# A change to a kernel

A Trainium2 kernel in raw Bass. Each change is traced through the code before it is run; then its result is given, and at the end why.

## The inputs

From the reference program:

~~~python
kernel_name = 'mk_xattn_ffn_d1_seqx_r4_0b0915'
~~~

The reference program's inputs, by name, type and shape:

~~~text
x: float32 [16, 128, 256]
ctx_1024: float32 [16, 128, 256]
L0_xattn_Wq: float32 [256, 256]
L0_xattn_bq: float32 [256]
L0_xattn_Wk: float32 [256, 256]
L0_xattn_bk: float32 [256]
L0_xattn_Wv: float32 [256, 256]
L0_xattn_bv: float32 [256]
L0_xattn_Wp: float32 [256, 256]
L0_xattn_bp: float32 [256]
L0_ffn_w_fc: float32 [1024, 256]
L0_ffn_b_fc: float32 [1024]
L0_ffn_w_proj: float32 [256, 1024]
L0_ffn_b_proj: float32 [256]
~~~

## The kernel

This version passes the check below. Parts that the changes do not touch are left out, as marked.

~~~python
from contextlib import ExitStack
import concourse.bass as bass
from concourse import mybir
B, S, E = 16, 128, 256
NH, HD = 16, 16
HID, BLK, MBITS = 1024, 32, 3
P = 128
RPH = S // NH
NJ = E // HD
NPAIR = B // 2
PT = 2 * S
KC = E // P
EPS = 1e-5
BIG = 1e30
SCALE = HD ** -0.5
TINY = 2.0 ** -126
MAGIC = 1.5 * 2.0 ** (23 - MBITS)
TERMS = [(0, 0), (0, 1), (0, 2), (1, 0), (1, 1), (2, 0)]
NT = len(TERMS)
GROUPS = 2 * 4
def build_program(nc, x, ctx, Wq, bq, Wk, bk, Wv, bv, Wp, bp, w_fc, b_fc, w_proj, b_proj, out):
    f32, bf16, i32 = mybir.dt.float32, mybir.dt.bfloat16, mybir.dt.int32
    ALU, ACT, AX = mybir.AluOpType, mybir.ActivationFunctionType, mybir.AxisListType
    x_v = x.rearrange("b s e -> s b e")
    ctx_v = ctx.rearrange("b s e -> s b e")
    out_v = out.rearrange("b s e -> s b e")
    es = ExitStack()
    with es:
        def sb(name, shape, dt=f32):
            return es.enter_context(nc.sbuf_tensor(name, shape, dt))
        def sem(name):
            return es.enter_context(nc.semaphore(name))
# ... lines 33 to 57 left out
        BP, BF, BO, BN = 0, E, E + HID, 2 * E + HID
# ... lines 59 to 71 left out
        X = sb("X", [P, B, E])
        XQ = sb("XQ", [P, B, E], bf16)
        cbuf = [sb(f"cbuf{n}", [P, 2, E]) for n in range(2)]
        st1 = sb("st1", [P, 2, 6])
        mv1 = sb("mv1", [P, 2, 2])
# ... lines 77 to 84 left out
        q_mem = [sb(f"q_mem{n}", [P, NJ * PT], bf16) for n in range(2)]
        k_mem = [sb(f"k_mem{n}", [P, NJ * PT], bf16) for n in range(2)]
        QS = [m[0:NT * HD, :] for m in q_mem]
        KS = [m[0:NT * HD, :] for m in k_mem]
        w_rows = q_mem[1][:, :].bitcast(f32)[:, 0:3 * KC * E].rearrange("p (t c e) -> p t c e", t=3, c=KC)
        wp_rows = k_mem[1][:, :].bitcast(f32)[:, 0:KC * E].rearrange("p (a e) -> p a e", a=KC)
        wp_perm = k_mem[1][:, :].bitcast(f32)[:, KC * E:2 * KC * E].rearrange("p (a c m) -> p a c m", a=KC, c=KC)
        VS = [sb(f"VS{n}", [3 * HD, NJ * PT], bf16) for n in range(2)]
        V1 = sb("V1", [P, 2, NH, 2 * HD])
        negm = sb("negm", [P, 2, 4], bf16)
        prob = sb("prob", [P, 2, 4, P])
        oT = sb("oT", [P, NJ, 2, 4, RPH])
        oden = [sb(f"oden{n}", [P, KC, 2, P]) for n in range(2)]
        lden = sb("lden", [P, KC * 2 * P])
        rden = sb("rden", [P, KC * 2 * P])
        off1 = lden
        nout = sb("nout", [P, KC * 2 * P])
        onrm = sb("onrm", [P, KC, 2, P])
        st2 = sb("st2", [P, 2, 6])
        mv2 = sb("mv2", [P, 2, 2])
        ve2 = sb("ve2", [P, 2])
        rs2 = sb("rs2", [P, 2])
        xn2 = sb("xn2", [P, 2, E])
        xr2 = sb("xr2", [P, 2, E])
        x_amax = sb("x_amax", [P, 2 * E // BLK])
        x_exp = sb("x_exp", [P, 2 * E // BLK])
        x_mag = sb("x_mag", [P, 2 * E // BLK])
        xqT = [sb(f"xqT{n}", [P, KC, P], bf16) for n in range(2)]
        hid = [m[:, :].bitcast(f32)[:, 0:HID] for m in q_mem]
        hrn = [m[:, :].bitcast(f32)[:, HID:2 * HID] for m in q_mem]
        hq = [m[:, 0:HID] for m in k_mem]
        h_amax = sb("h_amax", [P, HID // BLK])
        h_exp = sb("h_exp", [P, HID // BLK])
        h_mag = [sb(f"h_mag{n}", [P, HID // BLK]) for n in range(2)]
        hqT = [m[:, HID:2 * HID].rearrange("p (a t) -> p a t", t=P) for m in k_mem]
        res = [m[:, 0:E] for m in full[0:2]]
        bank = [es.enter_context(nc.psum_tensor(f"bank{n}", [P, 512], f32)) for n in range(8)]
        score_b, probT_b, proj_b = bank[0:2], bank[2:4], bank[5:7]
        misc_b, out_b = bank[4], bank[7]
        names = """x0_in x_in c_in wq_in wk_in wv_in wp_in bias_in brow_in fc_in pj_in
            iota perm_set row_cast col_cast row_bits consts wT_in wT_out wp_permuted b_step b_parts ones_set
            bn1 ag1 eps1 pow1 xn_ready tx_done tx_copied tc_done tc_copied
            proj_done proj_copied part0 rest1 part1 part2 q_stacked k_stacked v_stacked
            s_done max_done st_done exp_done av_done v_done v_copied
            o_copied o_moved lden_done rden_done newton onrm_done y_done y_copied
            bn2 ag2 eps2 pow2 xn2_done amax2 exp2 mag2 round2 xq_done
            w_amax_done w_exp_done w_mag_done w_round fc_ready wtr_done wtr_copied
            tq_done tq_copied f1_done gelu_done h_amax_done h_exp_done h_mag_done h_round hq_done
            th_done th_copied f2_done res_done stored0 stored1""".split()
        sm = {n: sem(n) for n in names}
        def quant_exp(eng, dst, src):
            return eng.tensor_scalar(dst.bitcast(i32), src.bitcast(i32), 0x7F800000, None, ALU.bitwise_and)
        def quant_mag(eng, dst, src):
            return eng.tensor_scalar(dst, src, TINY, MAGIC, ALU.max, ALU.mult)
        def apart():
            nc.vector.memset(tick[:, :], 0.0)
        def blocks(ap):
            return ap.rearrange("p (k b) -> p k b", b=BLK)
        def spread(ap, n):
            return ap.unsqueeze(2).to_broadcast([P, n, BLK])
        def head_cols(b, h):
            first = b * NH + h
            return slice(first, first + 2 * NH * (P - 1) + 1, 2 * NH)
        def y_bank(p):
            return out_b if type(p) is int and p == NPAIR - 1 else misc_b
        def c_bank(p):
            return out_b if type(p) is int and p == 0 else misc_b
        block = es.enter_context(nc.Block())
        def steps(eng, step):
            step(0, 0, True, False)
            with eng.Fori(1, NPAIR - 2, 2) as i:
                step(i, 1, False, False)
                step(i + 1, 0, False, False)
            step(NPAIR - 1, 1, False, True)
        def tiles(eng, tile):
            tile(0, 0, True, False)
            tile(1, 1, False, False)
            tile(2, 0, False, False)
            tile(3, 1, False, False)
            with eng.Fori(4, B - 3, 2) as t:
                tile(t, 0, False, False)
                tile(t + 1, 1, False, False)
            tile(B - 2, 0, False, False)
            tile(B - 1, 1, False, True)
        @block.sync
        def _(sp):
            for t, (W, arrived) in enumerate(((Wk, sm["wk_in"]), (Wq, sm["wq_in"]), (Wv, sm["wv_in"]))):
                for c in range(KC):
                    sp.dma_start(w_rows[:, t, c, :],
                                 W.rearrange("(j c d) e -> c d j e", c=KC, d=HD)[c]).then_inc(arrived, 16)
            with nc.allow_non_contiguous_dma(reason="biases, one element per partition"):
                for t, bb in enumerate((bk, bq, bv)):
                    for c in range(KC):
                        sp.dma_start(bias[:, t, c:c + 1],
                                     bb.rearrange("(j c d o) -> c d j o", c=KC, d=HD, o=1)[c]).then_inc(sm["bias_in"], 16)
            sp.dma_start(wp_rows[:, :, :], Wp.rearrange("(a p) e -> p a e", p=P)).then_inc(sm["wp_in"], 16)
            for bb, at, w in ((bp, BP, E), (b_fc, BF, HID), (b_proj, BO, E)):
                sp.dma_start(brow[:, at:at + w], bb.rearrange("(o n) -> o n", o=1)).then_inc(sm["brow_in"], 16)
            stacks = (KS, QS, VS)
            stacked = (sm["k_stacked"], sm["q_stacked"], sm["v_stacked"])
            use = [[[n for n, (_, b) in enumerate(TERMS) if b == m] for m in range(3)],
                   [[n for n, (a, _) in enumerate(TERMS) if a == m] for m in range(3)],
                   [[0], [1], [2]]]
            def stack(p, par):
                for t in range(3):
                    for m, made in enumerate((sm["part0"], sm["part1"], sm["part2"])):
                        sp.wait_ge(made, 3 * p + t + 1)
                        for n in use[t][m]:
                            sp.dma_start(stacks[t][par][HD * n:HD * n + HD, :], part[t][m][:, :])\
                              .then_inc(stacked[t], 16)
            stack(0, 0)
            sp.dma_start(fc_rows[:, :, :], w_fc.rearrange("(a p) e -> p a e", p=P)).then_inc(sm["fc_in"], 16)
            sp.dma_start(pj_rows[:, :, :], w_proj.rearrange("(a p) e -> p a e", p=P)).then_inc(sm["pj_in"], 16)
            def step(i, par, first, last):
                if not last:
                    if not first:
                        sp.wait_ge(sm["st_done"], GROUPS * i)
                    stack(i + 1, 1 - par)
                sp.wait_ge(sm["o_copied"], 2 * i + 2)
                sp.wait_ge(sm["onrm_done"], i)
                for g in range(4):
                    for n in range(2):
                        lo = 32 * g + HD * n
                        sp.dma_start(oden[n][:, :, :, 32 * g:32 * g + 32].rearrange("p c b x -> p (c b) x"),
                                     oT[lo:lo + HD, :, :, :, :].rearrange("p j b k r -> p (j b k r)"))\
                          .then_inc(sm["o_moved"], 16)
            steps(sp, step)
            def tile(t, par, first, last):
                sp.wait_ge(sm["res_done"], t + 1)
                sp.dma_start(out_v[:, bass.ds(t, 1), :], res[par]).then_inc(sm[f"stored{par}"], 16)
            tiles(sp, tile)
            for par in range(2):
                sp.wait_ge(sm[f"stored{par}"], 8 * B)
        @block.scalar
        def _(act):
            act.dma_start(X[:, 0:2, :], x_v[:, 0:2, :]).then_inc(sm["x0_in"], 16)
            act.dma_start(cbuf[0][:, :, :], ctx_v[:, 0:2, :]).then_inc(sm["c_in"], 16)
            def copy_proj(p, t):
                act.wait_ge(sm["proj_done"], 3 * p + t + 1)
                if type(p) is not int or p:
                    act.wait_ge(sm["part1"], 3 * p + t - 2)
                for c in range(KC):
                    ins = nc.scalar.activation(full[t][:, c * PT:(c + 1) * PT],
                                               proj_b[t % 2][:, c * PT:(c + 1) * PT],
                                               ACT.Identity, bias=bias[:, t, c:c + 1])
                ins.then_inc(sm["proj_copied"], 1)
            def copy_tx(p):
                act.wait_ge(sm["tx_done"], p + 1)
                if type(p) is not int or p:
                    act.wait_ge(sm["proj_done"], 3 * p - 1)
                nc.scalar.copy(xnT[:, :, :].rearrange("p k t -> p (k t)"), misc_b[:, :]).then_inc(sm["tx_copied"], 1)
            def copy_tc(p):
                act.wait_ge(sm["tc_done"], p + 1)
                if type(p) is not int or p:
                    act.wait_ge(sm["proj_done"], 3 * p)
                nc.scalar.copy(cT[:, :, :].rearrange("p k t -> p (k t)"), c_bank(p)[:, :]).then_inc(sm["tc_copied"], 1)
            def copy_v(i):
                act.wait_ge(sm["v_done"], i + 1)
                if type(i) is not int or i:
                    act.wait_ge(sm["av_done"], GROUPS * i)
                nc.scalar.copy(V1[:, :, :, 0:HD].rearrange("p b h d -> p (b h) d"),
                              misc_b[:, :].rearrange("p (h d) -> p h d", d=HD)).then_inc(sm["v_copied"], 1)
            nc.scalar.preload_act_table_set("natural_log_exp_and_others")
            copy_tc(0)
            for n in range(3):
                if n == 1:
                    copy_tx(0)
                act.wait_ge(sm["wT_in"], n + 1)
                nc.scalar.copy(wT[:, n, :, :, :].rearrange("p k c m -> p (k c m)"), bank[n][:, :])\
                    .then_inc(sm["wT_out"], 1)
            act.dma_start(X[:, 2:B, :], x_v[:, 2:B, :]).then_inc(sm["x_in"], 16)
            act.wait_ge(sm["bias_in"], 16 * 6)
            for t in range(3):
                copy_proj(0, t)
            def exps(i, k):
                act.wait_ge(sm["st_done"], GROUPS * i + k + 1)
                if k >= 2 or type(i) is not int or i:
                    act.wait_ge(sm["av_done"], GROUPS * i + k - 1)
                nc.scalar.activation(prob[:, k % 2, :, :].rearrange("p g t -> p (g t)"), probT_b[k % 2][:, :],
                                     ACT.Exp, scale=SCALE).then_inc(sm["exp_done"], 1)
            def invert(p):
                act.wait_ge(sm["o_moved"], 128 * p + 128)
                nc.scalar.activation(lden[:, :], oden[1][:, :, :, :].rearrange("p c b t -> p (c b t)"),
                                     ACT.Ln).then_inc(sm["lden_done"], 1)
                act.wait_ge(sm["lden_done"], p + 1)
                nc.scalar.activation(rden[:, :], lden[:, :], ACT.Exp, scale=-1.0).then_inc(sm["rden_done"], 1)
            def copy_out(i, b):
                act.wait_ge(sm["av_done"], GROUPS * i + 4 * b + 4)
                if b == 0:
                    act.wait_ge(sm["o_moved"], 128 * i)
                nc.scalar.copy(oT[:, :, b, :, :],
                               out_b[:, :].rearrange("p (k j r) -> p j k r", j=NJ, r=RPH))\
                    .then_inc(sm["o_copied"], 1)
            def step(i, par, first, last):
                if not last:
                    if not first:
                        act.wait_ge(sm["tc_done"], i)
                    act.dma_start(cbuf[1 - par][:, :, :], ctx_v[:, bass.ds(2 * i + 2, 2), :])\
                       .then_inc(sm["c_in"], 16)
                exps(i, 0)
                if not last:
                    copy_tc(i + 1)
                exps(i, 1)
                if not last:
                    copy_proj(i + 1, 0)
                    copy_tx(i + 1)
                copy_v(i)
                exps(i, 2)
                if not first:
                    invert(i - 1)
                if not last:
                    copy_proj(i + 1, 1)
                exps(i, 3)
                exps(i, 4)
                copy_out(i, 0)
                if not last:
                    copy_proj(i + 1, 2)
                for k in range(5, GROUPS):
                    exps(i, k)
                copy_out(i, 1)
            steps(act, step)
            def gelu(t, par):
                for n in range(2):
                    act.wait_ge(sm["f1_done"], 2 * t + n + 1)
                    if type(t) is not int or t >= 2:
                        act.wait_ge(sm["h_round"], t - 1)
                    nc.scalar.activation(hid[par][:, 512 * n:512 * n + 512], bank[2 * par + n][:, :],
                                         ACT.Gelu).then_inc(sm["gelu_done"], 1)
            gelu(0, 0)
            def copy_th(t, par):
                act.wait_ge(sm["th_done"], t + 1)
                if type(t) is not int or t >= 2:
                    act.wait_ge(sm["f2_done"], t - 1)
                nc.scalar.copy(hqT[par][:, :, :].rearrange("p a t -> p (a t)"),
                               bank[5][:, :].bitcast(bf16)).then_inc(sm["th_copied"], 1)
            def tile(t, par, first, last):
                if not last:
                    gelu(t + 1, 1 - par)
                if not first:
                    copy_th(t - 1, 1 - par)
            tiles(act, tile)
            copy_th(B - 1, 1)
        @block.gpsimd
        def _(pool):
            nc.gpsimd.iota(col_i[:, :], pattern=[[1, P]], base=0, channel_multiplier=0).then_inc(sm["iota"], 1)
            nc.gpsimd.iota(colt_i[:, :], pattern=[[1, NJ], [NJ, RPH]], base=0, channel_multiplier=0).then_inc(sm["iota"], 1)
            nc.gpsimd.iota(colp_i[:, :], pattern=[[1, RPH], [RPH, NH]], base=0, channel_multiplier=0).then_inc(sm["iota"], 1)
            nc.gpsimd.iota(row_i[:, :], pattern=[[0, 1]], base=0, channel_multiplier=1).then_inc(sm["iota"], 1)
            nc.gpsimd.memset(neg_half[:, :], -0.5).then_inc(sm["ones_set"], 1)
            nc.gpsimd.memset(V1[:, :, :, :], 1.0).then_inc(sm["ones_set"], 1)
            nc.gpsimd.memset(ones_b[:, :], 1.0).then_inc(sm["ones_set"], 1)
            nc.gpsimd.memset(bpart[:, :], 0.0).then_inc(sm["ones_set"], 1)
            def power1(p):
                pool.wait_ge(sm["eps1"], p + 1)
                nc.gpsimd.tensor_tensor(rs1[:, :], ve1[:, :], neg_half[:, :], ALU.pow).then_inc(sm["pow1"], 1)
            def power2(p):
                pool.wait_ge(sm["eps2"], p + 1)
                nc.gpsimd.tensor_tensor(rs2[:, :], ve2[:, :], neg_half[:, :], ALU.pow).then_inc(sm["pow2"], 1)
            def round_rows(p):
                pool.wait_ge(sm["round2"], p + 1)
                nc.gpsimd.tensor_tensor(XQ[:, bass.ds(2 * p, 2), :].rearrange("p b (k c) -> p (b k) c", c=BLK),
                                        blocks(xr2[:, :, :].rearrange("p b e -> p (b e)")),
                                        spread(x_mag[:, :], 2 * E // BLK), ALU.subtract).then_inc(sm["xq_done"], 1)
            def split(p, t):
                pool.wait_ge(sm["part0"], 3 * p + t + 1)
                nc.gpsimd.tensor_tensor(rest[t][:, :], full[t][:, :], part[t][0][:, :], ALU.subtract)\
                    .then_inc(sm["rest1"], 1)
                nc.gpsimd.tensor_tensor(part[t][1][:, :], full[t][:, :], part[t][0][:, :], ALU.subtract)\
                    .then_inc(sm["part1"], 1)
                pool.wait_ge(sm["rest1"], 3 * p + t + 1)
                pool.wait_ge(sm["part1"], 3 * p + t + 1)
                nc.gpsimd.tensor_tensor(part[t][2][:, :], rest[t][:, :], part[t][1][:, :], ALU.subtract)\
                    .then_inc(sm["part2"], 1)
# ... lines 358 to 360 left out
            split(0, 2)
            def step(i, par, first, last):
                if not last:
                    power1(i + 1)
                    split(i + 1, 0)
                    split(i + 1, 1)
                else:
                    round_off(0, fc_rows, fc_q)
                    round_off(1, pj_rows, pj_q)
                if not first:
                    power2(i - 1)
                if not last:
                    split(i + 1, 2)
                if not first:
                    round_rows(i - 1)
            def round_off(n, rows, dst):
                pool.wait_ge(sm["w_round"], 4 * n + 4)
                nc.gpsimd.tensor_tensor(blocks(dst[:, :, :].rearrange("p a e -> p (a e)")),
                                        blocks(rows[:, :, :].rearrange("p a e -> p (a e)")),
                                        spread(w_mag[n][:, :], HID * KC // BLK), ALU.subtract)\
                    .then_inc(sm["fc_ready"], 1)
            steps(pool, step)
            def tile(t, par, first, last):
                pool.wait_ge(sm["h_round"], t + 1)
                if type(t) is not int or t >= 2:
                    pool.wait_ge(sm["th_done"], t - 1)
                nc.gpsimd.tensor_tensor(blocks(hq[par][:, :]), blocks(hrn[par][:, :]),
                                        spread(h_mag[par][:, :], HID // BLK), ALU.subtract)\
                    .then_inc(sm["hq_done"], 1)
                if type(t) is int and t == 2:
                    power2(NPAIR - 1)
                if type(t) is int and t == 3:
                    round_rows(NPAIR - 1)
            tiles(pool, tile)
        @block.vector
        def _(dve):
            V = nc.vector
# ... lines 398 to 413 left out
            def stats1(p):
                if type(p) is int and p == 0:
                    dve.wait_ge(sm["x0_in"], 16)
                else:
                    dve.wait_ge(sm["x_in"], 16)
                for b in range(2):
                    V.bn_stats(st1[:, b, :], X[:, bass.ds(2 * p + b, 1), :].rearrange("p o e -> p (o e)"))\
                        .then_inc(sm["bn1"], 1)
                dve.wait_ge(sm["bn1"], 2 * p + 2)
# ... lines 423 to 427 left out
            def norm1(p):
                dve.wait_ge(sm["pow1"], p + 1)
                if type(p) is not int or p:
                    dve.wait_ge(sm["tx_done"], p)
                for b in range(2):
                    V.tensor_scalar(xn[:, b, :], X[:, bass.ds(2 * p + b, 1), :].rearrange("p o e -> p (o e)"),
                                    mv1[:, b, 0:1], rs1[:, b:b + 1], ALU.subtract, ALU.mult)\
                        .then_inc(sm["xn_ready"], 1)
            stacked = (sm["k_stacked"], sm["q_stacked"], sm["v_stacked"])
            n_dma = (NT, NT, 3)
            def part_a(p, t):
                dve.wait_ge(sm["proj_copied"], 3 * p + t + 1)
                if type(p) is not int or p:
                    dve.wait_ge(stacked[t], 16 * n_dma[t] * p)
                V.tensor_copy(part[t][0][:, :], full[t][:, :]).then_inc(sm["part0"], 1)
            def split(t):
                dve.wait_ge(sm["part0"], t + 1)
                V.tensor_tensor(part[t][1][:, :], full[t][:, :], part[t][0][:, :], ALU.subtract)\
                    .then_inc(sm["part1"], 1)
                V.tensor_tensor(rest[t][:, :], full[t][:, :], part[t][0][:, :], ALU.subtract)\
                    .then_inc(sm["rest1"], 1)
                dve.wait_ge(sm["rest1"], t + 1)
                V.tensor_tensor(part[t][2][:, :], rest[t][:, :], part[t][1][:, :], ALU.subtract)\
                    .then_inc(sm["part2"], 1)
# ... lines 452 to 470 left out
            part_a(0, 2)
            dve.wait_ge(sm["wp_in"], 16)
            for a in range(KC):
                V.tensor_copy(wp_perm[:, a, :, :].rearrange("p c (d j) -> p c d j", d=HD),
# ... lines 475 to 478 left out
            def split_biases():
                dve.wait_ge(sm["brow_in"], 48)
                V.tensor_copy(bpart[0:1, :], brow[:, :]).then_inc(sm["b_parts"], 1)
                dve.wait_ge(sm["b_parts"], 1)
                V.tensor_tensor(brow_r[:, :], brow[:, :], bpart[0:1, :], ALU.subtract).then_inc(sm["b_parts"], 1)
                dve.wait_ge(sm["b_parts"], 2)
                V.tensor_copy(brow_m[:, :], brow_r[:, :]).then_inc(sm["b_parts"], 1)
                V.tensor_copy(bpart[32:33, :], brow_r[:, :]).then_inc(sm["b_parts"], 1)
                dve.wait_ge(sm["b_parts"], 4)
                V.tensor_tensor(bpart[64:65, :], brow_r[:, :], brow_m[:, :], ALU.subtract).then_inc(sm["b_parts"], 1)
            split_biases()
            def maxes(i, k):
                dve.wait_ge(sm["s_done"], GROUPS * i + k + 1)
                if k >= 2 or type(i) is not int or i:
                    dve.wait_ge(sm["st_done"], GROUPS * i + k - 1)
                V.tensor_reduce(negm[:, k % 2, :], score_b[k % 2][:, :].rearrange("p (g t) -> p g t", g=4),
                                axis=AX.X, op=ALU.max, negate=True).then_inc(sm["max_done"], 1)
            def normalise(p):
                dve.wait_ge(sm["o_moved"], 128 * p + 128)
                dve.wait_ge(sm["rden_done"], p + 1)
                V.tensor_tensor(off1[:, :], oden[1][:, :, :, :].rearrange("p c b t -> p (c b t)"), rden[:, :],
                                ALU.mult).then_inc(sm["newton"], 1)
                V.scalar_tensor_tensor(nout[:, :], oden[0][:, :, :, :].rearrange("p c b t -> p (c b t)"), -1.0,
                                       rden[:, :], ALU.mult, ALU.mult).then_inc(sm["newton"], 1)
                dve.wait_ge(sm["newton"], 2 * p + 2)
                V.scalar_tensor_tensor(onrm[:, :, :, :].rearrange("p c b t -> p (c b t)"), off1[:, :], 2.0,
                                       nout[:, :], ALU.subtract, ALU.mult).then_inc(sm["onrm_done"], 1)
            def normalise_last():
                dve.wait_ge(sm["o_moved"], 128 * NPAIR)
                V.reciprocal(rden[:, :], oden[1][:, :, :, :].rearrange("p c b t -> p (c b t)"))\
                    .then_inc(sm["newton"], 1)
                dve.wait_ge(sm["newton"], 2 * NPAIR - 1)
                dve.wait_ge(sm["y_done"], NPAIR - 1)
                V.tensor_tensor(onrm[:, :, :, :].rearrange("p c b t -> p (c b t)"),
                                oden[0][:, :, :, :].rearrange("p c b t -> p (c b t)"), rden[:, :],
                                ALU.mult).then_inc(sm["onrm_done"], 1)
            def residual(p):
                dve.wait_ge(sm["y_done"], p + 1)
                xp = X[:, bass.ds(2 * p, 2), :].rearrange("p b e -> p (b e)")
                V.tensor_tensor(xp, y_bank(p)[:, :], xp, ALU.add).then_inc(sm["y_copied"], 1)
                dve.wait_ge(sm["y_copied"], p + 1)
                apart()
                for b in range(2):
                    V.bn_stats(st2[:, b, :], X[:, bass.ds(2 * p + b, 1), :].rearrange("p o e -> p (o e)"))\
                        .then_inc(sm["bn2"], 1)
                dve.wait_ge(sm["bn2"], 2 * p + 2)
# ... lines 525 to 529 left out
            def quantise(p):
                dve.wait_ge(sm["pow2"], p + 1)
                for b in range(2):
                    V.tensor_scalar(xn2[:, b, :], X[:, bass.ds(2 * p + b, 1), :].rearrange("p o e -> p (o e)"),
                                    mv2[:, b, 0:1], rs2[:, b:b + 1], ALU.subtract, ALU.mult)\
                        .then_inc(sm["xn2_done"], 1)
                dve.wait_ge(sm["xn2_done"], 2 * p + 2)
                flat = xn2[:, :, :].rearrange("p b e -> p (b e)")
                V.tensor_reduce(x_amax[:, :], blocks(flat), axis=AX.X, op=ALU.max,
                                apply_absolute_value=True).then_inc(sm["amax2"], 1)
                dve.wait_ge(sm["amax2"], p + 1)
                quant_exp(V, x_exp[:, :], x_amax[:, :]).then_inc(sm["exp2"], 1)
                dve.wait_ge(sm["exp2"], p + 1)
                if type(p) is not int or p:
                    dve.wait_ge(sm["xq_done"], p)
                quant_mag(V, x_mag[:, :], x_exp[:, :]).then_inc(sm["mag2"], 1)
# ... lines 546 to 548 left out
            def round_weights(n, q):
                rows, arrived = ((fc_rows, sm["fc_in"]), (pj_rows, sm["pj_in"]))[n]
                dve.wait_ge(arrived, 16)
                u = 4 * n + q
# ... lines 553 to 555 left out
                V.tensor_reduce(w_amax[:, :], blocks(flat), axis=AX.X, op=ALU.max,
                                apply_absolute_value=True).then_inc(sm["w_amax_done"], 1)
                dve.wait_ge(sm["w_amax_done"], u + 1)
                quant_exp(V, w_exp[:, :], w_amax[:, :]).then_inc(sm["w_exp_done"], 1)
# ... lines 560 to 562 left out
                V.tensor_tensor(blocks(flat), blocks(flat), spread(mag, nb), ALU.add)\
                    .then_inc(sm["w_round"], 1)
            def step(i, par, first, last):
                maxes(i, 0)
                maxes(i, 1)
                if not last:
                    stats1(i + 1)
                if first:
                    round_weights(0, 0)
                maxes(i, 2)
                if not last:
                    norm1(i + 1)
                if first:
                    round_weights(0, 1)
                maxes(i, 3)
                if not last:
                    part_a(i + 1, 0)
                maxes(i, 4)
                if not first:
                    normalise(i - 1)
                if not last:
                    part_a(i + 1, 1)
                if first:
                    round_weights(0, 2)
                maxes(i, 5)
                if not first:
                    residual(i - 1)
                if first:
                    round_weights(0, 3)
                    round_weights(1, 0)
                maxes(i, 6)
                if not last:
                    part_a(i + 1, 2)
                if first:
                    round_weights(1, 1)
                    round_weights(1, 2)
                maxes(i, 7)
                if not first:
                    quantise(i - 1)
                else:
                    round_weights(1, 3)
                if last:
                    copy_weights()
            def copy_weights():
                for n in range(4):
                    dve.wait_ge(sm["wtr_done"], n + 1)
                    dst = wfcT if n < 2 else wpjT
                    d = dst[:, :, :].rearrange("p a e -> p (a e)")[:, (n % 2) * HID:(n % 2 + 1) * HID]
                    V.tensor_copy(d, bank[5 + n % 2][:, :].bitcast(bf16)).then_inc(sm["wtr_copied"], 1)
            steps(dve, step)
            def copy_tq(t, par):
                dve.wait_ge(sm["tq_done"], t + 1)
                if type(t) is not int or t >= 2:
                    dve.wait_ge(sm["f1_done"], 2 * t - 2)
                V.tensor_copy(xqT[par][:, :, :].rearrange("p k t -> p (k t)"),
                              bank[4][:, 0:P].bitcast(bf16)).then_inc(sm["tq_copied"], 1)
            copy_tq(0, 0)
            copy_tq(1, 1)
            def tile(t, par, first, last):
                dve.wait_ge(sm["gelu_done"], 2 * t + 2)
                V.tensor_reduce(h_amax[:, :], blocks(hid[par][:, :]), axis=AX.X, op=ALU.max,
                                apply_absolute_value=True).then_inc(sm["h_amax_done"], 1)
                dve.wait_ge(sm["h_amax_done"], t + 1)
                quant_exp(V, h_exp[:, :], h_amax[:, :]).then_inc(sm["h_exp_done"], 1)
                dve.wait_ge(sm["h_exp_done"], t + 1)
                if type(t) is not int or t >= 2:
                    dve.wait_ge(sm["hq_done"], t - 1)
                quant_mag(V, h_mag[par][:, :], h_exp[:, :]).then_inc(sm["h_mag_done"], 1)
                dve.wait_ge(sm["h_mag_done"], t + 1)
                V.tensor_tensor(blocks(hrn[par][:, :]), blocks(hid[par][:, :]),
                                spread(h_mag[par][:, :], HID // BLK), ALU.add).then_inc(sm["h_round"], 1)
                if type(t) is not int or t < B - 2:
                    copy_tq(t + 2, par)
                if type(t) is not int or t >= 2:
                    add_res(t - 2, par)
                elif t == 1:
                    normalise_last()
                if type(t) is int and t == 2:
                    residual(NPAIR - 1)
                if type(t) is int and t == 3:
                    quantise(NPAIR - 1)
            def add_res(t, par):
                dve.wait_ge(sm["f2_done"], t + 1)
                if type(t) is not int or t >= 2:
                    dve.wait_ge(sm[f"stored{par}"], 8 * (t - par))
                V.tensor_tensor(res[par], bank[6 + par][:, 0:E],
                                X[:, bass.ds(t, 1), :].rearrange("p o e -> p (o e)"), ALU.add)\
                    .then_inc(sm["res_done"], 1)
            tiles(dve, tile)
            add_res(B - 2, 0)
            add_res(B - 1, 1)
        @block.tensor
        def _(pe):
            T = nc.tensor
            def trans_x(p):
                pe.wait_ge(sm["xn_ready"], 2 * p + 2)
                if type(p) is not int or p:
                    pe.wait_ge(sm["tc_copied"], p + 1)
                dst = misc_b[:, :].rearrange("p (k r b h) -> p k r b h", k=KC, r=RPH, b=2)
                for b in range(2):
                    for k in range(KC):
                        ins = T.transpose(dst[:, k, :, b, :], xn[:, b, P * k:P * k + P], perm_f[:, :])
                ins.then_inc(sm["tx_done"], 1)
            def trans_c(p, par):
                pe.wait_ge(sm["c_in"], 16 * p + 16)
                dst = c_bank(p)[:, :].rearrange("p (k r b h) -> p k r b h", k=KC, r=RPH, b=2)
                for b in range(2):
                    for k in range(KC):
                        ins = T.transpose(dst[:, k, :, b, :], cbuf[par][:, b, P * k:P * k + P], perm_f[:, :])
                ins.then_inc(sm["tc_done"], 1)
            def project(p, t):
                if t < 2:
                    pe.wait_ge(sm[("tc_copied", "tx_copied")[t]], p + 1)
                if t == 2 or type(p) is not int or p:
                    pe.wait_ge(sm["proj_copied"], 3 * p + (0, -1, 1)[t])
                src = xnT if t == 1 else cT
                for c in range(KC):
                    for k in range(KC):
                        ins = T.matmul(proj_b[t % 2][:, c * PT:(c + 1) * PT], wT[:, t, k, c, :], src[:, k, :],
                                       start=(k == 0), stop=(k == KC - 1))
                ins.then_inc(sm["proj_done"], 1)
            pe.wait_ge(sm["perm_set"], 2)
            trans_c(0, 0)
            for n in range(3):
                pe.wait_ge(sm[("wk_in", "wq_in", "wv_in")[n]], 32)
                for k in range(KC):
                    for c in range(KC):
                        ins = T.transpose(bank[n][:, (KC * k + c) * P:(KC * k + c + 1) * P],
                                          w_rows[:, n, c, P * k:P * k + P], ident_f[:, :])
                ins.then_inc(sm["wT_in"], 1)
                if n == 0:
                    trans_x(0)
            for t in range(3):
                pe.wait_ge(sm["wT_out"], t + 1)
                project(0, t)
            pe.wait_ge(sm["wp_permuted"], 2)
            for c in range(KC):
                for a in range(KC):
                    ins = T.transpose(bank[3][:, (KC * c + a) * P:(KC * c + a + 1) * P],
                                      wp_perm[:, a, c, :], ident_f[:, :])
            ins.then_inc(sm["wT_in"], 1)
            def heads(k):
                return k // 4, [4 * g + k % 4 for g in range(4)]
            def scores(i, k, par):
                if k >= 2 or type(i) is not int or i:
                    pe.wait_ge(sm["max_done"], GROUPS * i + k - 1)
                b, hs = heads(k)
                T.matmul(score_b[k % 2][:, :], ident_b[:, :], mask_q[:, :, :].rearrange("p g t -> p (g t)"),
                         start=True, stop=False)
                for g, h in enumerate(hs):
                    ins = T.matmul(score_b[k % 2][:, g * P:(g + 1) * P], QS[par][:, head_cols(b, h)],
                                   KS[par][:, head_cols(b, h)], start=False, stop=(g == 3))
                ins.then_inc(sm["s_done"], 1)
            def scores_t(i, k, par):
                if k >= 2 or type(i) is not int or i:
                    pe.wait_ge(sm["exp_done"], GROUPS * i + k - 1)
                b, hs = heads(k)
                T.matmul(probT_b[k % 2][:, :], ident_b[:, :], mask_k[:, :, :].rearrange("p g t -> p (g t)"),
                         start=True, stop=False)
                for g, h in enumerate(hs):
                    T.matmul(probT_b[k % 2][:, g * P:(g + 1) * P], KS[par][:, head_cols(b, h)],
                             QS[par][:, head_cols(b, h)], start=False, stop=False)
                pe.wait_ge(sm["max_done"], GROUPS * i + k + 1)
                for g in range(4):
                    ins = T.matmul(probT_b[k % 2][:, g * P:(g + 1) * P],
                                   negm[:, k % 2, g:g + 1].to_broadcast([P, P]), ident_b[:, :],
                                   start=False, stop=(g == 3))
                ins.then_inc(sm["st_done"], 1)
            def values(i, par):
                pe.wait_ge(sm["v_stacked"], 48 * i + 48)
                if type(i) is not int or i < NPAIR - 1:
                    pe.wait_ge(sm["tx_copied"], i + 2)
                for b in range(2):
                    for h in range(NH):
                        n = b * NH + h
                        ins = T.matmul(misc_b[:, n * HD:(n + 1) * HD], VS[par][:, head_cols(b, h)], fold_v[:, :],
                                       start=True, stop=True)
                ins.then_inc(sm["v_done"], 1)
            def attend(i, k):
                pe.wait_ge(sm["exp_done"], GROUPS * i + k + 1)
                if k == 0:
                    pe.wait_ge(sm["v_copied"], i + 1)
                b, hs = heads(k)
                if k % 4 == 0 and (b or type(i) is not int or i):
                    pe.wait_ge(sm["o_copied"], 2 * i + b)
                for g, h in enumerate(hs):
                    ins = T.matmul(out_b[32 * g:32 * g + 32, (k % 4) * P:(k % 4 + 1) * P], V1[:, b, h, :],
                                   prob[:, k % 2, g, :], start=True, stop=True)
                ins.then_inc(sm["av_done"], 1)
            def project_out(p):
                pe.wait_ge(sm["onrm_done"], p + 1)
                if type(p) is not int or p < NPAIR - 1:
                    pe.wait_ge(sm["v_copied"], p + 2)
                for b in range(2):
                    o = y_bank(p)[:, b * E:(b + 1) * E]
                    T.matmul(o, ones_b[:, :], bpart[:, BP:BP + E], start=True, stop=False)
                    for c in range(KC):
                        ins = T.matmul(o, onrm[:, c, b, :], wpT[:, c, :], start=False, stop=(c == KC - 1))
                ins.then_inc(sm["y_done"], 1)
            pe.wait_ge(sm["wT_out"], 4)
            pe.wait_ge(sm["b_parts"], 5)
            pe.wait_ge(sm["consts"], 1)
            def step(i, par, first, last):
                pe.wait_ge(sm["q_stacked"], 16 * NT * (i + 1))
                pe.wait_ge(sm["k_stacked"], 16 * NT * (i + 1))
                scores(i, 0, par)
                scores(i, 1, par)
                scores_t(i, 0, par)
                scores(i, 2, par)
                if not last:
                    trans_c(i + 1, 1 - par)
                scores_t(i, 1, par)
                scores(i, 3, par)
                if not last:
                    project(i + 1, 0)
                    trans_x(i + 1)
                scores_t(i, 2, par)
                scores(i, 4, par)
                values(i, par)
                attend(i, 0)
                if not last:
                    project(i + 1, 1)
                attend(i, 1)
                scores_t(i, 3, par)
                scores(i, 5, par)
                if not first:
                    project_out(i - 1)
                attend(i, 2)
                scores_t(i, 4, par)
                scores(i, 6, par)
                if not last:
                    project(i + 1, 2)
                else:
                    trans_weights(0)
                attend(i, 3)
                scores_t(i, 5, par)
                scores(i, 7, par)
                if last:
                    trans_weights(1)
                attend(i, 4)
                scores_t(i, 6, par)
                if last:
                    trans_weights(2)
                attend(i, 5)
                scores_t(i, 7, par)
                if last:
                    trans_weights(3)
                attend(i, 6)
                attend(i, 7)
            def trans_weights(n):
# ... lines 813 to 816 left out
                for a in range(8):
                    if n < 2:
                        src = fc_q[:, a, P * n:P * n + P]
                    else:
                        m, f = divmod(8 * (n - 2) + a, KC)
                        src = pj_q[:, f, P * m:P * m + P]
                    ins = T.transpose(dst[:, a, :], src, ident_b[:, :])
                ins.then_inc(sm["wtr_done"], 1)
            steps(pe, step)
            def trans_q(t):
                if type(t) is int and t == B - 2:
                    pe.wait_ge(sm["xq_done"], NPAIR)
                if type(t) is int and t == 0:
                    pe.wait_ge(sm["xq_done"], NPAIR - 1)
                    pe.wait_ge(sm["wtr_copied"], 4)
                else:
                    pe.wait_ge(sm["tq_copied"], t)
                for k in range(KC):
                    ins = T.transpose(bank[4][:, 0:P].bitcast(bf16)[:, k * P:(k + 1) * P],
                                      XQ[:, bass.ds(t, 1), P * k:P * k + P].rearrange("p o e -> p (o e)"),
                                      ident_b[:, :])
                ins.then_inc(sm["tq_done"], 1)
            def ffn_up(t, par):
                pe.wait_ge(sm["tq_copied"], t + 1)
                if type(t) is int and t == 0:
                    pe.wait_ge(sm["max_done"], GROUPS * NPAIR)
                if type(t) is not int or t >= 2:
                    pe.wait_ge(sm["gelu_done"], 2 * t - 2)
                for n in range(2):
                    o = bank[2 * par + n][:, :]
                    T.matmul(o, ones_b[:, :], bpart[:, BF + 512 * n:BF + 512 * n + 512], start=True, stop=False)
                    for k in range(KC):
                        ins = T.matmul(o, xqT[par][:, k, :], wfcT[:, k, 512 * n:512 * n + 512],
# ... lines 850 to 854 left out
            def trans_h(t, par):
                pe.wait_ge(sm["hq_done"], t + 1)
                if type(t) is not int or t >= 1:
                    pe.wait_ge(sm["th_copied"], t)
                dst = bank[5][:, :].bitcast(bf16).rearrange("p (a m) -> p a m", m=P)
                for a in range(HID // P):
                    ins = T.transpose(dst[:, a, :], hq[par][:, a * P:(a + 1) * P], ident_b[:, :])
                ins.then_inc(sm["th_done"], 1)
            def ffn_down(t, par):
                pe.wait_ge(sm["th_copied"], t + 1)
                if type(t) is int and t == 1:
                    pe.wait_ge(sm["y_copied"], NPAIR)
                if type(t) is not int or t >= 2:
                    pe.wait_ge(sm["res_done"], t - 1)
                o = bank[6 + par][:, 0:E]
                T.matmul(o, ones_b[:, :], bpart[:, BO:BO + E], start=True, stop=False)
                for a in range(HID // P):
                    ins = T.matmul(o, hqT[par][:, a, :], wpjT[:, a, :], start=False, stop=(a == HID // P - 1))
                ins.then_inc(sm["f2_done"], 1)
            def tile(t, par, first, last):
                if not last:
                    ffn_up(t + 1, 1 - par)
                    if type(t) is not int or t < B - 2:
                        trans_q(t + 2)
                if type(t) is not int or t >= 2:
                    ffn_down(t - 2, par)
                if not first:
                    trans_h(t - 1, 1 - par)
                if type(t) is int and t == 1:
                    project_out(NPAIR - 1)
# ... lines 885 to 888 left out
_INS = ['x', 'ctx_1024', 'L0_xattn_Wq', 'L0_xattn_bq', 'L0_xattn_Wk', 'L0_xattn_bk', 'L0_xattn_Wv', 'L0_xattn_bv',
        'L0_xattn_Wp', 'L0_xattn_bp', 'L0_ffn_w_fc', 'L0_ffn_b_fc', 'L0_ffn_w_proj', 'L0_ffn_b_proj']
def kernel(**inputs):
# ... lines 892 to 897 left out
    for name in _INS:
        a = np.ascontiguousarray(inputs[name])
        arrays[f"in_{name}"] = a
        args.append(nc.dram_tensor(f"in_{name}", a.shape, mb.dt.from_np(a.dtype), kind="ExternalInput").ap())
    args.append(nc.dram_tensor("out_0", (B, S, E), mb.dt.float32, kind="ExternalOutput").ap())
# ... lines 903 to 906 left out
~~~

## The check

Each version is built for the chip and then run in the instruction-level simulator with its race detector on. The run must end, and the outputs must be finite and agree with the reference within bounds. A version can fail by a data race, a semaphore race, a deadlock, NaN or inf, wrong values, a read of memory that it has not written, or a refusal by the build. The simulator fills memory that was never written with NaN and refuses most reads of bytes that still belong to an earlier tile.

## Change 1, to the kernel above

~~~diff
--- before.py
+++ after.py
@@ -121,7 +121,7 @@
         bank = [es.enter_context(nc.psum_tensor(f"bank{n}", [P, 512], f32)) for n in range(8)]
         score_b, probT_b, proj_b = bank[0:2], bank[2:4], bank[5:7]
         misc_b, out_b = bank[4], bank[7]
-        names = """x0_in x_in c_in wq_in wk_in wv_in wp_in bias_in brow_in fc_in pj_in
+        names = """x0_in x_in c0_in c1_in wq_in wk_in wv_in wp_in bias_in brow_in fc_in pj_in
             iota perm_set row_cast col_cast row_bits consts wT_in wT_out wp_permuted b_step b_parts ones_set
             bn1 ag1 eps1 pow1 xn_ready tx_done tx_copied tc_done tc_copied
             proj_done proj_copied part0 rest1 part1 part2 q_stacked k_stacked v_stacked
@@ -196,6 +196,9 @@
             sp.dma_start(fc_rows[:, :, :], w_fc.rearrange("(a p) e -> p a e", p=P)).then_inc(sm["fc_in"], 16)
             sp.dma_start(pj_rows[:, :, :], w_proj.rearrange("(a p) e -> p a e", p=P)).then_inc(sm["pj_in"], 16)
             def step(i, par, first, last):
+                if type(i) is not int or i < NPAIR - 2:
+                    sp.wait_ge(sm["tc_done"], i + 1)
+                    sp.dma_start(cbuf[par][:, :, :], ctx_v[:, bass.ds(2 * i + 4, 2), :]).then_inc(sm[f"c{par}_in"], 16)
                 if not last:
                     if not first:
                         sp.wait_ge(sm["st_done"], GROUPS * i)
@@ -208,7 +211,12 @@
                         sp.dma_start(oden[n][:, :, :, 32 * g:32 * g + 32].rearrange("p c b x -> p (c b) x"),
                                      oT[lo:lo + HD, :, :, :, :].rearrange("p j b k r -> p (j b k r)"))\
                           .then_inc(sm["o_moved"], 16)
-            steps(sp, step)
+            step(0, 0, True, False)
+            with sp.Fori(1, NPAIR - 4, 2) as i:
+                step(i, 1, False, False)
+                step(i + 1, 0, False, False)
+            for i in range(NPAIR - 3, NPAIR):
+                step(i, i % 2, False, i == NPAIR - 1)
             def tile(t, par, first, last):
                 sp.wait_ge(sm["res_done"], t + 1)
                 sp.dma_start(out_v[:, bass.ds(t, 1), :], res[par]).then_inc(sm[f"stored{par}"], 16)
@@ -218,7 +226,7 @@
         @block.scalar
         def _(act):
             act.dma_start(X[:, 0:2, :], x_v[:, 0:2, :]).then_inc(sm["x0_in"], 16)
-            act.dma_start(cbuf[0][:, :, :], ctx_v[:, 0:2, :]).then_inc(sm["c_in"], 16)
+            act.dma_start(cbuf[0][:, :, :], ctx_v[:, 0:2, :]).then_inc(sm["c0_in"], 16)
             def copy_proj(p, t):
                 act.wait_ge(sm["proj_done"], 3 * p + t + 1)
                 if type(p) is not int or p:
@@ -252,6 +260,7 @@
                 act.wait_ge(sm["wT_in"], n + 1)
                 nc.scalar.copy(wT[:, n, :, :, :].rearrange("p k c m -> p (k c m)"), bank[n][:, :])\
                     .then_inc(sm["wT_out"], 1)
+            act.dma_start(cbuf[1][:, :, :], ctx_v[:, 2:4, :]).then_inc(sm["c1_in"], 16)
             act.dma_start(X[:, 2:B, :], x_v[:, 2:B, :]).then_inc(sm["x_in"], 16)
             act.wait_ge(sm["bias_in"], 16 * 6)
             for t in range(3):
@@ -276,11 +285,6 @@
                                out_b[:, :].rearrange("p (k j r) -> p j k r", j=NJ, r=RPH))\
                     .then_inc(sm["o_copied"], 1)
             def step(i, par, first, last):
-                if not last:
-                    if not first:
-                        act.wait_ge(sm["tc_done"], i)
-                    act.dma_start(cbuf[1 - par][:, :, :], ctx_v[:, bass.ds(2 * i + 2, 2), :])\
-                       .then_inc(sm["c_in"], 16)
                 exps(i, 0)
                 if not last:
                     copy_tc(i + 1)
@@ -289,9 +293,9 @@
                     copy_proj(i + 1, 0)
                     copy_tx(i + 1)
                 copy_v(i)
-                exps(i, 2)
                 if not first:
                     invert(i - 1)
+                exps(i, 2)
                 if not last:
                     copy_proj(i + 1, 1)
                 exps(i, 3)
@@ -664,7 +668,7 @@
                         ins = T.transpose(dst[:, k, :, b, :], xn[:, b, P * k:P * k + P], perm_f[:, :])
                 ins.then_inc(sm["tx_done"], 1)
             def trans_c(p, par):
-                pe.wait_ge(sm["c_in"], 16 * p + 16)
+                pe.wait_ge(sm[f"c{par}_in"], 8 * (p - par) + 16)
                 dst = c_bank(p)[:, :].rearrange("p (k r b h) -> p k r b h", k=KC, r=RPH, b=2)
                 for b in range(2):
                     for k in range(KC):
~~~

### Trace

1. The diff, hunk by hunk.
   - Names: `c_in` becomes `c0_in` and `c1_in`, one semaphore more.
   - sync `step`: for i below 6 it waits `tc_done >= i+1`, then loads `ctx_v[2i+4 : 2i+6]` into `cbuf[par]`, raising `c{par}_in`.
   - sync driver: `steps(sp, step)` becomes step 0, `Fori(1, 4, 2)`, and static steps 5, 6, 7.
   - scalar setup: pair 0 raises `c0_in`; pair 1 goes into `cbuf[1]` after the `wT` copies, raising `c1_in`.
   - scalar `step`: the `tc_done >= i` wait and the context DMA go.
   - scalar `step`: `invert(i-1)` now comes before `exps(i, 2)`.
   - tensor `trans_c`: waits `c{par}_in >= 8*(p-par)+16`.

2. Names. Printed uses of `c_in` were the setup load, the step load and `trans_c`; all three are changed. The list stays near 110 names against the 256 on the core, of which some are reserved. No tensor is added.

3. Does the new loop visit each step once with the right parity? The old `Fori(1, 6, 2)` ran i = 1, 3, 5 and so steps 1 to 6. `Fori(1, 4, 2)` runs i = 1, 3: steps 1(par 1), 2(0), 3(1), 4(0). The static tail gives 5(1), 6(0), 7(1, last). Eight steps, parity always i mod 2, and `last` only at 7.

4. Which pairs are loaded, and within bounds? Step 0 loads ctx[4:6], pair 2, into `cbuf[0]`. Step 1 loads ctx[6:8], pair 3, into `cbuf[1]`. Step 4, the largest index in the loop, loads ctx[12:14], pair 6. Step 5 is an int below 6 and loads ctx[14:16], pair 7. Steps 6 and 7 skip. With the two setup loads, pairs 0 to 7 are covered once and the last slice ends at B = 16. Had step 6 stayed in the symbolic loop, it would have asked for ctx[16:18]; the peeling avoids that. The DMA shapes match: [128, 2, 256] fp32 on both sides.

5. Do the tensor engine's thresholds match?
   - p=0, par=0: 16, met by pair 0.
   - p=1, par=1: 8*0+16 = 16, met by pair 1 from the scalar queue.
   - p=2: 32, met by pairs 0 and 2. p=3: 32 on `c1_in`, pairs 1 and 3.
   - p=6: 64, pairs 0, 2, 4, 6. p=7: 8*6+16 = 64, pairs 1, 3, 5, 7.
   `trans_c(i+1, 1-par)` passes the parity of i+1, so f-string and buffer agree.

6. Can partial increments of two loads on one semaphore satisfy a wait? The Trainium skill's DMA page warns that two in-flight DMAs sharing a semaphore can fill each other's count. On `c0_in`, pair 2 is issued after `tc_done >= 1`; that increment comes from `trans_c(0)`, which itself waited for the full 16. Pair 4 is issued after `tc_done >= 3`, after `trans_c(2)` waited for 32. On `c1_in`, pair 3 needs `tc_done >= 2`, after `trans_c(1)` waited for 16. So each semaphore has one load in flight at a time, and different issuers of the first and second load do not matter.

7. Does a load overwrite context still being transposed? Step i writes `cbuf[i%2]`, last read by `trans_c(i)`. The increment sits on its last transpose, and matmuls complete in program order according to the tensor engine page, so `tc_done >= i+1` covers all four reads. The earlier write of the buffer is ordered through the same chain. Step 5: `tc_done >= 6` covers pair 5 before pair 7 lands.

8. The early load of pair 1. `cbuf[1]` is a tensor of its own, with no printed alias, and no load precedes it. Its first printed reader is `trans_c(1)`, behind `c1_in >= 16`. Allocations at lines 77 to 84 are left out, so nothing is assumed about them.

9. Does the removed `tc_done >= i` wait on scalar carry something else? Before step i, scalar has already run `copy_tc(i)`, which waits `tc_done >= i+1`. The removed wait was weaker and orders nothing more.

10. Can sync's new wait close a cycle? Step 0 needs `tc_done >= 1`, from `trans_c(0)` in setup, fed by a scalar load issued at the start. Step 3 needs `tc_done >= 4`, from `trans_c(3)` in tensor step 2. That needs pair 3, issued in sync step 1. Sync leaves step 1 after `o_copied >= 4` (scalar step 1) and `onrm_done >= 1` (vector step 1, `normalise(0)`), neither of which needs `trans_c(3)`. Step 5 needs `trans_c(5)` in tensor step 4, whose pair came from sync step 3. The following wait `st_done >= 8*i` is later than `trans_c(i)` in tensor order anyway. No added stall reaches back.

11. Does `invert(i-1)` before `exps(i, 2)` deadlock? It waits `o_moved >= 128*i`, the eight DMAs of each sync step 0 to i-1. For i=1, sync step 0 needs `stack(1)`, meaning parts of pair 1 (made in step 0 by scalar, vector and GpSimd), then `o_copied >= 2` from scalar step 0, and `onrm_done >= 0`. For i=4, sync step 3 needs `o_copied >= 8` from scalar step 3 and `onrm_done >= 3`, which is `normalise(2)` in vector step 3 after `maxes(3, 4)`. For i=7, sync step 6 needs `onrm_done >= 6`, `normalise(5)` in vector step 6. None needs `exps(i, 2)`. Its inner wait `lden_done` follows its own Ln, already issued.

12. Does the move expose a buffer? `off1 = lden`, so vector writes bytes that `invert` overwrites. For p = 3, `invert(3)` waits `o_moved >= 512`; sync issued those moves only after `onrm_done >= 3`, so `normalise(2)` has finished with `off1` and `rden`. `oden[1]` is rewritten by sync step 4 only after `onrm_done >= 4`, and `normalise(3)` follows `rden_done >= 4`, which follows Ln. The protection lies in `o_moved` and not in `exps`. For p=0 there is no earlier `normalise`.

13. Does the delayed `exps(i, 2)` lose protection of `prob[0]`? Its waits `st_done >= 8i+3` and `av_done >= 8i+1` travel with it. `exps` stay in the order 0, 1, 2, 3, so the `exp_done` counts keep their meaning. `attend(i, 0)` and `attend(i, 1)` need exps 0 and 1 and `copy_v`, all before `invert`; tensor's `scores_t(i, 3)` needs `exp_done >= 8i+2`, also before it. `project(i+1, 1)` does not depend on exp 2.

14. Weighing. The riskiest new access is the sync load into `cbuf[par]`, closed by `sp.wait_ge(sm["tc_done"], i + 1)` together with the per-parity thresholds. The second is the earlier `invert`, closed by `sp.wait_ge(sm["onrm_done"], i)` ahead of the moves. Parts of `kernel`, `quantise`, `residual`, `round_weights`, `stats1` and `trans_weights` are left out; the printed lines show no fault. The forecast is a pass.

Verdict before the run: it passes the check (chance of passing: 93 in 100).

### Result

The version passed the check.

## Why change 1 passed

A near version failed with a semaphore race:

~~~text
SemaphoreRace: PE (I-1787) waits for semaphore $103 c_in >= 16, which can be met by Activation (I-389) (incremented it to 16) and also by SP (I-95) (incremented it to 32): on hardware the wait may pass after either.
~~~

From that version to this one:

~~~diff
--- before.py
+++ after.py
@@ -122,5 +122,5 @@
         score_b, probT_b, proj_b = bank[0:2], bank[2:4], bank[5:7]
         misc_b, out_b = bank[4], bank[7]
-        names = """x0_in x_in c0_in c_in wq_in wk_in wv_in wp_in bias_in brow_in fc_in pj_in
+        names = """x0_in x_in c0_in c1_in wq_in wk_in wv_in wp_in bias_in brow_in fc_in pj_in
             iota perm_set row_cast col_cast row_bits consts wT_in wT_out wp_permuted b_step b_parts ones_set
             bn1 ag1 eps1 pow1 xn_ready tx_done tx_copied tc_done tc_copied
@@ -199,5 +199,5 @@
                 if type(i) is not int or i < NPAIR - 2:
                     sp.wait_ge(sm["tc_done"], i + 1)
-                    sp.dma_start(cbuf[par][:, :, :], ctx_v[:, bass.ds(2 * i + 4, 2), :]).then_inc(sm["c_in"], 16)
+                    sp.dma_start(cbuf[par][:, :, :], ctx_v[:, bass.ds(2 * i + 4, 2), :]).then_inc(sm[f"c{par}_in"], 16)
                 if not last:
                     if not first:
@@ -261,5 +261,5 @@
                 nc.scalar.copy(wT[:, n, :, :, :].rearrange("p k c m -> p (k c m)"), bank[n][:, :])\
                     .then_inc(sm["wT_out"], 1)
-            act.dma_start(cbuf[1][:, :, :], ctx_v[:, 2:4, :]).then_inc(sm["c_in"], 16)
+            act.dma_start(cbuf[1][:, :, :], ctx_v[:, 2:4, :]).then_inc(sm["c1_in"], 16)
             act.dma_start(X[:, 2:B, :], x_v[:, 2:B, :]).then_inc(sm["x_in"], 16)
             act.wait_ge(sm["bias_in"], 16 * 6)
@@ -669,8 +669,5 @@
                 ins.then_inc(sm["tx_done"], 1)
             def trans_c(p, par):
-                if type(p) is int and p == 0:
-                    pe.wait_ge(sm["c0_in"], 16)
-                else:
-                    pe.wait_ge(sm["c_in"], 16 * p)
+                pe.wait_ge(sm[f"c{par}_in"], 8 * (p - par) + 16)
                 dst = c_bank(p)[:, :].rearrange("p (k r b h) -> p k r b h", k=KC, r=RPH, b=2)
                 for b in range(2):
~~~

The context loads now come from two issuers: scalar loads pairs 0 and 1, and sync loads the rest from inside its `step`. The place most easily broken is pair 1 in `cbuf[1]` next to pair 2 in `cbuf[0]`. Sync's `sp.wait_ge(sm["tc_done"], i + 1)` at i=0 shows only that `trans_c(0)` is done, so pair 1 may still be in flight when pair 2 is issued.

The line that keeps this right is `pe.wait_ge(sm[f"c{par}_in"], 8 * (p - par) + 16)`, with loads that raise `c{par}_in`. Pair 1 alone can bring `c1_in` to 16, because sync raises `c1_in` first for pair 3, after `tc_done >= 2`, which follows `trans_c(1)`.

In the near version both loads raised `c_in`, and `trans_c(1)` waited for `16 * p` = 16. The message names that wait: PE for `c_in >= 16`, met by Activation (I-389) or by SP (I-95). The message gives engines and values, not slices, but the code fixes them: only `trans_c(1)` waits for 16, the scalar queue raises `c_in` only for pair 1, and sync raises it to 32 with pair 2, since pair 3 waits for `tc_done >= 2`.

The deciding rule lies behind the message (an increment that a wait for a load does not count must be ordered after the wait or after the increments that it counts). The Trainium skill's DMA page gives the chip side: two DMAs in flight on one semaphore can fill each other's count, hence one semaphore per in-flight slot.

The trace in hindsight. The forecast was right. Step 6 decided it, with the thresholds of step 5: each of `c0_in` and `c1_in` has one load in flight at a time. Recounted: pairs 2 and 3 wait for 32, pairs 6 and 7 for 64.

Step 2 is false in one number: "The list stays near 110 names". The printed list holds 89 names, still below the 256 on the core, of which some are reserved, so its conclusion stands.

Step 6 tested each semaphore by itself and did not spell out that pairs 1 and 2 can be in flight together, which is what separate names are for.

The pass, in the simulator only, settles the deadlock doubts of steps 10 and 11 and the buffer doubts of steps 7, 12 and 13. Step 8 left open the allocations left out.

To carry over. When double-buffer loads are moved to another issuing queue, check for each wait whether a load of the other buffer that it does not count raises the same semaphore and is ordered neither after the wait nor after the loads that it counts; if so, give each buffer its own semaphore and recount the thresholds per parity.
